# A change to a kernel

A Trainium2 kernel in Tile for eight cores. Each change is traced through the code before it is run; then its result is given, and at the end why.

## The reference

~~~python
import numpy as np
import jax
import jax.numpy as jnp
def _softmax(x, axis=-1):
    return jax.nn.softmax(x, axis=axis)
def _gelu(x):
    return jax.nn.gelu(x, approximate=True)
def _silu(x):
    return jax.nn.silu(x)
def _sigmoid(x):
    return jax.nn.sigmoid(x)
def _layernorm(x, axis=-1, eps=1e-05):
    m = jnp.mean(x, axis=axis, keepdims=True)
    v = jnp.var(x, axis=axis, keepdims=True)
    return (x - m) / jnp.sqrt(v + eps)
def _scatter_add(tgt, idx, src, axis=0):
    return tgt.at[idx].add(src)
def _segment_sum(src, seg, n):
    return jax.ops.segment_sum(src, seg, n)
kernel_name = 'mk_xattn_seq_d1_seqx_r4_30b351'
def setup_float32(seed: int=0):
    np.random.seed(seed)
    _w = jnp.asarray
    def _rec_inputs():
        import jax
        import jax.numpy as jnp
        _rk = jax.random.key(0)
        x = -0.0001233 + 1 * jax.random.normal(jax.random.fold_in(_rk, 1), (128, 128, 320), jnp.float32)
        _lenS = 128 - jax.random.randint(jax.random.fold_in(_rk, 7), (128,), 0, max(1, 128 // 4) + 1, jnp.int32)
        _lenS2 = 128 - jax.random.randint(jax.random.fold_in(_rk, 8), (128,), 0, max(1, 128 // 4) + 1, jnp.int32)
        _ctx_2048P = jax.random.normal(jax.random.fold_in(_rk, 11), (128, 16, 512), jnp.float32)
        _ctx_2048c = jax.random.dirichlet(jax.random.fold_in(_rk, 511), 0.3 * jnp.ones((16,), jnp.float32), (128, 128))
        _ctx_2048t = jnp.einsum('bsk,bkd->bsd', _ctx_2048c, _ctx_2048P)
        _ctx_2048t = _ctx_2048t * jax.lax.rsqrt(jnp.mean(jnp.square(_ctx_2048t)) + 1e-12) * 0.953939
        ctx_2048 = 0.00266749 + 0.998873 * (_ctx_2048t + 0.3 * jax.random.normal(jax.random.fold_in(_rk, 611), (128, 128, 512), jnp.float32))
        return (x, ctx_2048)
    x, ctx_2048 = _rec_inputs()
    def _L0_xattn_setup():
        import jax, jax.numpy as jnp
        import numpy as np
        B, S, C = (2, 1024, 320)
        CA = 512
        HEADS = 20
        HD = C // HEADS
        N_TXT, N_OBJ, N_OTH, N_IP = (77, 4, 4, 16)
        SCALE_OBJ = SCALE_OTH = SCALE_IP = 1.0
        RESCALE = 1.0
        def _heads(x):
            b, l, _ = x.shape
            return x.reshape(b, l, HEADS, HD).transpose(0, 2, 1, 3)
        def _merge(x):
            b, h, l, d = x.shape
            return x.transpose(0, 2, 1, 3).reshape(b, l, h * d)
        def _sdpa(q, k, v):
            scale = 1.0 / np.sqrt(HD).astype(np.float32)
            s = jnp.einsum('bhqd,bhkd->bhqk', q, k) * scale
            p = jax.nn.softmax(s, axis=-1)
            return jnp.einsum('bhqk,bhkd->bhqd', p, v)
        key = jax.random.key(0)
        ks = jax.random.split(key, 16)
        g = lambda k, shp, fan: jax.random.normal(k, shp, jnp.float32) / np.sqrt(fan).astype(np.float32)
        return {'hidden_states': jax.random.normal(ks[0], (B, S, C), jnp.float32), 'encoder_hidden_states': jax.random.normal(ks[1], (B, N_TXT + N_OBJ + N_OTH + N_IP, CA), jnp.float32), 'to_q_w': g(ks[2], (C, C), C), 'to_k_w': g(ks[3], (CA, C), CA), 'to_v_w': g(ks[4], (CA, C), CA), 'to_k_object_w': g(ks[5], (CA, C), CA), 'to_v_object_w': g(ks[6], (CA, C), CA), 'to_k_others_w': g(ks[7], (CA, C), CA), 'to_v_others_w': g(ks[8], (CA, C), CA), 'to_k_ip_w': g(ks[9], (CA, C), CA), 'to_v_ip_w': g(ks[10], (CA, C), CA), 'to_out_w': g(ks[11], (C, C), C), 'to_out_b': jnp.zeros((C,), jnp.float32)}
    _L0_xattn_all = _L0_xattn_setup()
    _L0_xattn_in = {k: v for k, v in _L0_xattn_all.items() if k in ('to_q_w', 'to_k_w', 'to_v_w', 'to_k_object_w', 'to_v_object_w', 'to_k_others_w', 'to_v_others_w', 'to_k_ip_w', 'to_v_ip_w', 'to_out_w', 'to_out_b')}
    del _L0_xattn_all
    return {'x': x, 'ctx_2048': ctx_2048, 'L0_xattn_to_q_w': _L0_xattn_in['to_q_w'], 'L0_xattn_to_k_w': _L0_xattn_in['to_k_w'], 'L0_xattn_to_v_w': _L0_xattn_in['to_v_w'], 'L0_xattn_to_k_object_w': _L0_xattn_in['to_k_object_w'], 'L0_xattn_to_v_object_w': _L0_xattn_in['to_v_object_w'], 'L0_xattn_to_k_others_w': _L0_xattn_in['to_k_others_w'], 'L0_xattn_to_v_others_w': _L0_xattn_in['to_v_others_w'], 'L0_xattn_to_k_ip_w': _L0_xattn_in['to_k_ip_w'], 'L0_xattn_to_v_ip_w': _L0_xattn_in['to_v_ip_w'], 'L0_xattn_to_out_w': _L0_xattn_in['to_out_w'], 'L0_xattn_to_out_b': _L0_xattn_in['to_out_b']}
def reference_float32(x, ctx_2048, L0_xattn_to_q_w, L0_xattn_to_k_w, L0_xattn_to_v_w, L0_xattn_to_k_object_w, L0_xattn_to_v_object_w, L0_xattn_to_k_others_w, L0_xattn_to_v_others_w, L0_xattn_to_k_ip_w, L0_xattn_to_v_ip_w, L0_xattn_to_out_w, L0_xattn_to_out_b):
    import jax
    import jax.numpy as jnp
    def _L0_xattn_ref(hidden_states, encoder_hidden_states, to_q_w, to_k_w, to_v_w, to_k_object_w, to_v_object_w, to_k_others_w, to_v_others_w, to_k_ip_w, to_v_ip_w, to_out_w, to_out_b):
        import jax, jax.numpy as jnp
        import numpy as np
        B, S, C = (2, 1024, 320)
        CA = 512
        HEADS = 20
        HD = C // HEADS
        N_TXT, N_OBJ, N_OTH, N_IP = (77, 4, 4, 16)
        SCALE_OBJ = SCALE_OTH = SCALE_IP = 1.0
        RESCALE = 1.0
        def _heads(x):
            b, l, _ = x.shape
            return x.reshape(b, l, HEADS, HD).transpose(0, 2, 1, 3)
        def _merge(x):
            b, h, l, d = x.shape
            return x.transpose(0, 2, 1, 3).reshape(b, l, h * d)
        def _sdpa(q, k, v):
            scale = 1.0 / np.sqrt(HD).astype(np.float32)
            s = jnp.einsum('bhqd,bhkd->bhqk', q, k) * scale
            p = jax.nn.softmax(s, axis=-1)
            return jnp.einsum('bhqk,bhkd->bhqd', p, v)
        residual = hidden_states
        end = N_TXT
        ehs_txt = encoder_hidden_states[:, :end]
        ehs_obj = encoder_hidden_states[:, end:end + N_OBJ]
        ehs_oth = encoder_hidden_states[:, end + N_OBJ:end + N_OBJ + N_OTH]
        ehs_ip = encoder_hidden_states[:, end + N_OBJ + N_OTH:]
        q = _heads(hidden_states @ to_q_w)
        h_txt = _sdpa(q, _heads(ehs_txt @ to_k_w), _heads(ehs_txt @ to_v_w))
        h_obj = _sdpa(q, _heads(ehs_obj @ to_k_object_w), _heads(ehs_obj @ to_v_object_w))
        h_oth = _sdpa(q, _heads(ehs_oth @ to_k_others_w), _heads(ehs_oth @ to_v_others_w))
        h_ip = _sdpa(q, _heads(ehs_ip @ to_k_ip_w), _heads(ehs_ip @ to_v_ip_w))
        out = _merge(h_txt) + SCALE_OBJ * _merge(h_obj) + SCALE_OTH * _merge(h_oth) + SCALE_IP * _merge(h_ip)
        out = out @ to_out_w + to_out_b
        out = (out + residual) / RESCALE
        return out
    x = _L0_xattn_ref(x, ctx_2048, L0_xattn_to_q_w, L0_xattn_to_k_w, L0_xattn_to_v_w, L0_xattn_to_k_object_w, L0_xattn_to_v_object_w, L0_xattn_to_k_others_w, L0_xattn_to_v_others_w, L0_xattn_to_k_ip_w, L0_xattn_to_v_ip_w, L0_xattn_to_out_w, L0_xattn_to_out_b)
    return x
_drawn_inputs = setup_float32
def setup_float32(seed=0):
    import zlib
    import numpy as np
    out = dict(_drawn_inputs(seed))
    spreads = {'L0_xattn_to_out_b': (0.0, 0.1)}
    factors = {}
    for name, (base, spread) in spreads.items():
        noise = np.random.default_rng([zlib.crc32(name.encode()), seed]).standard_normal(out[name].shape)
        drawn = base * np.exp(spread * noise) if base else spread * noise
        out[name] = jnp.asarray(drawn.astype(out[name].dtype))
    for name, factor in factors.items():
        out[name] = (out[name] * factor).astype(out[name].dtype)
    return out
def setup_inputs():
    return {k: jnp.asarray(v).astype(jnp.bfloat16) for k, v in setup_float32(0).items()}
def reference(**inputs):
    out = reference_float32(**{k: v.astype(jnp.float32) for k, v in inputs.items()})
    return jax.tree.map(lambda v: v.astype(jnp.bfloat16), out)
~~~

## The kernel

This version passes the check below.

~~~python
import contextlib
import itertools
from concourse import mybir, bass
from concourse.libnrt import get_dma_mask_from_physical, logical_to_physical_core_id, PhysicalAddress
from concourse.masks import make_identity
P = 128
BF = mybir.dt.bfloat16
F32 = mybir.dt.float32
AF = mybir.ActivationFunctionType
ALU = mybir.AluOpType
AX = mybir.AxisListType
NB, S, C, CA, H, D = 16, 128, 320, 512, 20, 16
SEGS = [(0, 0, 77, 0), (3, 85, 128, 77)]
NK = 120
PFX = "L0_xattn_to_"
WK = ["k_w", "k_object_w", "k_others_w", "k_ip_w"]
WV = ["v_w", "v_object_w", "v_others_w", "v_ip_w"]
NCHUNK = 8
PER = NB // NCHUNK
NLAND = 4
SEND = 17
BIG = 2.0 ** 90
PE_SUM, PE_RES = 6, 7
SPLIT = 5
TR, OP, LATE = 13, 15, 8
PTB = (3, 3, 3)
MANUAL = {mybir.EngineType.SP, mybir.EngineType.Pool}
def input_shard_spec():
    return {}
def kernel(tc, ins, outs):
    nc = tc.nc
    x, ctx = ins["x"], ins["ctx_2048"]
    out = outs[0]
    ov = out.rearrange("b q c -> q b c")
    w = {k[len(PFX):]: v for k, v in ins.items() if k.startswith(PFX)}
    NG = NB // 4
    keep = contextlib.ExitStack()
    const = keep.enter_context(tc.sbuf_pool(name="const", bufs=1))
    ps = keep.enter_context(tc.psum_pool(name="ps", bufs=2))
    with (
        keep,
        contextlib.ExitStack() as fast,
    ):
        big = fast.enter_context(tc.sbuf_pool(name="big", bufs=1))
        work = fast.enter_context(tc.sbuf_pool(name="work", bufs=2))
        wq = const.tile([P, 6, C], BF, name="wq")
        wkv = [const.tile([P, 4, 2 * C], BF, name=f"wkv{s}") for s in range(4)]
        wo = const.tile([P, 3, C], BF, name="wo")
        bias = const.tile([P, C], BF, name="bias")
        xTs = [big.tile([P, 5, 256], BF, name=f"xT{g}") for g in range(NG)]
        cTs = [big.tile([P, 4, 512], BF, name=f"cT{g}") for g in range(NG)]
        vaug = [big.tile([P, 4, 4, H, D + 1], BF, name=f"vaug{i}") for i in range(2)]
        st = [big.tile([P, 4, H, D + 1], BF, name=f"st{i}") for i in range(2)]
        wide = lambda j: PER * C + 2 * (j % NLAND == NLAND - 1)
        mine = [big.tile([P, wide(j)], BF, name=f"mine{j}") for j in range(NCHUNK)]
        land = [big.tile([P, 7, wide(j)], BF, name=f"land{j}") for j in range(NLAND)]
        ident = const.tile([P, P], BF, name="ident")
        mk = const.tile([P, 4], F32, name="mk")
        me = const.tile([P, 1], F32, name="me")
        mo = const.tile([P, 1], F32, name="mo")
        rsum = const.tile([P, 4 * H], F32, name="rsum")
        esum = const.tile([P, NB, 3], F32, name="esum")
        ones = const.tile([P, 1], BF, name="ones")
        spsum = ps.tile([P, 2, 512], F32, name="s", tag="s")
        pid = nc.sync.partition_id()
        def load_xT(g):
            src = x[bass.ds(pid * NB + 4 * g, 4)].rearrange("b (i t) c -> (b i) (t c)", t=2)
            nc.sync.dma_start_transpose(out=xTs[g][:], in_=src)
        def load_cT(g):
            nc.sync.dma_start_transpose(out=cTs[g][:], in_=ctx[bass.ds(pid * NB + 4 * g, 4)].rearrange("b s c -> (b s) c"))
        def load_xn(g):
            xn = work.tile([P, 4, C], BF, name="xn")
            nc.sync.dma_start(out=xn[:], in_=x[bass.ds(pid * NB + 4 * g, 4)].rearrange("b q c -> q b c"))
            return xn
        def load_k(eng, s):
            eng.dma_start(out=wkv[s][:, :, 0:C], in_=w[WK[s]].rearrange("(k p) c -> p k c", p=P))
        def load_v(eng, s):
            eng.dma_start(out=wkv[s][:, :, C:2 * C], in_=w[WV[s]].rearrange("(k p) c -> p k c", p=P))
        qw, ow = w["q_w"], w["out_w"]
        nc.scalar.dma_start(out=wq[:, 0:2, :], in_=qw[0:256].rearrange("(k p) c -> p k c", p=P))
        nc.scalar.dma_start(out=wq[0:64, 2, :], in_=qw[256:320])
        nc.scalar.dma_start(out=wq[64:128, 3, :], in_=qw[0:64])
        nc.scalar.dma_start(out=wq[:, 4:6, :], in_=qw[64:320].rearrange("(k p) c -> p k c", p=P))
        load_k(nc.scalar, 0)
        load_xT(0)
        cs = const.tile([NB, 8, CA], BF, name="cs")
        nc.sync.dma_start(out=cs[:], in_=ctx[bass.ds(pid * NB, NB), 77:85, :])
        load_cT(0)
        for i in (3, 1, 2):
            load_k(nc.sync, i)
        for i in (1, 2, 0, 3):
            load_v(nc.sync, i)
        load_xT(1)
        junk = const.tile([P, 512], BF, name="junk")
        nc.gpsimd.memset(junk[:], 0.0)
        nc.vector.memset(wq[64:128, 2, :], 0.0)
        nc.vector.memset(wq[0:64, 3, :], 0.0)
        nc.gpsimd.memset(mk[:], 1.0)
        nc.gpsimd.memset(rsum[:], 0.0)
        nc.gpsimd.memset(ones[:], 1.0)
        nc.gpsimd.memset(land[-1][:, :, PER * C:], 0.0)
        nc.gpsimd.memset(mine[-1][:, PER * C:], 0.0)
        nc.gpsimd.affine_select(out=mk[:], in_=mk[:], pattern=[[-32, 4]], compare_op=ALU.is_ge, fill=0.0, base=0, channel_multiplier=1)
        nc.gpsimd.affine_select(out=mk[:], in_=mk[:], pattern=[[32, 4]], compare_op=ALU.is_ge, fill=0.0, base=15, channel_multiplier=-1)
        nc.vector.tensor_reduce(out=me[:], in_=mk[:], axis=AX.X, op=ALU.add)
        nc.vector.tensor_scalar(mo[:], me[:], -1.0, 1.0, ALU.mult, ALU.add)
        make_identity(nc, ident[:])
        nc.vector.memset(vaug[0][:], 0.0)
        nc.vector.memset(st[0][:, :, :, D:D + 1], 1.0)
        nc.vector.memset(st[1][:, :, :, D:D + 1], 1.0)
        nc.gpsimd.memset(vaug[1][:], 0.0)
        def misc(shape, dt=F32):
            return ps.tile(shape, dt, name="m", tag="m")
        def proj(g, zs):
            xT, cT = xTs[g], cTs[g]
            if g not in res:
                q = work.tile([P, 5, 256], BF, name="q")
                ke = work.tile([P, 5, 256], BF, name="ke")
                ko = work.tile([P, 5, 256], BF, name="ko")
                kr = work.tile([P, 3, 512], BF, name="kr")
                res[g] = (q, ke, ko, vaug[g % 2], kr)
            q, ke, ko, va, kr = res[g]
            s1 = st[g % 2]
            nz = len(zs)
            nb, z0 = 2 * nz, zs[0]
            bsl = slice(z0, 4, 3 - nz)
            zsl = slice(z0, z0 + nz)
            csl = slice(128 * z0, 128 * (z0 + nz))
            def keys(t, row, a=0, b=NK):
                if isinstance(row, int):
                    return t[:, row, 0:256].rearrange("p (z s) -> p z s", z=2)[:, zsl, a:b]
                return t[:, row, 0:256].rearrange("p n (z s) -> p n z s", z=2)[:, :, zsl, a:b]
            ks = {0: [(0, 0), (1, 1), (2, 2)], 1: [(3, 2), (4, 3), (5, 4)]}
            cv = cT[:].rearrange("p k (b s) -> p k b s", b=4)
            xv = xT[:].rearrange("p k (b i) -> p k b i", b=4)
            def kvproj(col):
                pk = misc([P, nb, 128])
                for s, a, b, o in SEGS:
                    for k in range(4):
                        nc.tensor.matmul(pk[:, :, o:o + b - a], lhsT=wkv[s][:, k, col:col + 128], rhs=cv[:, k, bsl, a:b],
                                         start=k == 0, stop=k == 3)
                return pk
            def kvhalf(pk, i, col):
                for s, a, b, o in SEGS:
                    for k in range(4):
                        for n in range(2):
                            nc.tensor.matmul(pk[64 * n:64 * n + 64, i, :, o:o + b - a], lhsT=wkv[s][:, k, col:col + 64],
                                             rhs=cv[:, k, 2 * n + z0:2 * n + z0 + nz, a:b], start=k == 0, stop=k == 3)
            for m in range(2):
                pq = misc([P, 2, nb, 64])
                for par in range(2):
                    for n, (kw, kx) in enumerate(ks[par]):
                        nc.tensor.matmul(pq[:, par], lhsT=wq[:, kw, m * 128:m * 128 + 128], rhs=xv[:, kx, bsl, :], start=n == 0, stop=n == 2)
                qv = q[:, 2 * m:2 * m + 2, csl].rearrange("p n (b i t) -> p t (n b) i", b=nz, t=2) if nz == 2 else \
                    q[:, 2 * m:2 * m + 2, csl].rearrange("p n (i t) -> p t n i", t=2)
                nc.scalar.copy(qv, pq[:])
                yield
            pq = misc([P, 2, nz, 64])
            for par in range(2):
                for n, (kw, kx) in enumerate(ks[par]):
                    for h in range(2):
                        nc.tensor.matmul(pq[64 * h:64 * h + 64, par], lhsT=wq[:, kw, 256:320],
                                         rhs=xv[:, kx, 2 * h + z0:2 * h + z0 + nz, :], start=n == 0, stop=n == 2)
            nc.scalar.copy(q[:, 4, csl].rearrange("p (b i t) -> p t b i", b=nz, t=2), pq[:])
            yield
            for m in range(2):
                pk = kvproj(128 * m)
                pv_ = pk[:, :, 0:NK].rearrange("p (n b) s -> p n b s", n=2)
                nc.scalar.activation(keys(ke, slice(2 * m, 2 * m + 2)), pv_, AF.Copy, scale=me[:])
                nc.vector.tensor_scalar(keys(ko, slice(2 * m, 2 * m + 2)), pv_, mo[:], None, ALU.mult)
                yield
            pk = misc([P, 1, nz, 128])
            kvhalf(pk, 0, 256)
            nc.scalar.activation(keys(ke, 4), pk[:, 0, :, 0:NK], AF.Copy, scale=me[:])
            nc.vector.tensor_scalar(keys(ko, 4), pk[:, 0, :, 0:NK], mo[:], None, ALU.mult)
            for dst, src in ((ke, kes), (ko, kos)):
                for m in range(2):
                    nc.gpsimd.tensor_copy(keys(dst, slice(2 * m, 2 * m + 2), NK, P), src[:, m, g, :, zsl, :])
                for n in range(2):
                    rr = slice(64 * n, 64 * n + 64)
                    nc.gpsimd.tensor_copy(keys(dst, 4, NK, P)[rr], src[rr, 2, g, n, zsl, :])
            yield
            pk = misc([P, 1, nz, 128])
            kvhalf(pk, 0, C)
            nc.scalar.copy(keys(kr, 0), pk[:, 0, :, 0:NK])
            yield
            for m in range(2):
                pk = kvproj(384 + 128 * m)
                nc.scalar.copy(kr[:, 1 + m, :].rearrange("p (n z s) -> p n z s", n=2, z=2)[:, :, zsl, 0:NK],
                               pk[:, :, 0:NK].rearrange("p (n b) s -> p n b s", n=2))
                yield
            for z in zs:
                tv = misc([P, 5, 128], BF)
                nc.tensor.transpose(tv[0:NK, 0], kr[:, 0, z * 128:z * 128 + NK], ident[:])
                for n in range(2):
                    c0 = (2 * n + z) * 128
                    for m in range(2):
                        nc.tensor.transpose(tv[0:NK, 1 + 2 * n + m], kr[:, 1 + m, c0:c0 + NK], ident[:])
                nc.vector.tensor_copy(s1[0:NK, z:4:2, 0:4, 0:D], tv[0:NK, 0].rearrange("p (b h d) -> p b h d", b=2, d=D))
                nc.vector.tensor_copy(s1[0:NK, z:4:2, 4:H, 0:D], tv[0:NK, 1:5].rearrange("p (b m) (h d) -> p b (m h) d", b=2, d=D))
                if z == zs[-1]:
                    if zs[0] == 0:
                        for s in (1, 2):
                            nc.sync.dma_start(out=vaug[g % 2][NK + 4 * (s - 1):NK + 4 * s, :, s],
                                              in_=vdram[:, :, :].rearrange("(s t b) h d -> s t b h d", s=2, t=4)[s - 1, :, 4 * g:4 * g + 4])
                    for s, a, b, o in SEGS:
                        nc.sync.dma_start(out=va[o:o + b - a, bsl, s], in_=s1[o:o + b - a, bsl])
                yield
        kes = const.tile([P, 3, NG, 2, 2, 8], BF, name="kes")
        kos = const.tile([P, 3, NG, 2, 2, 8], BF, name="kos")
        vsp = const.tile([P, H, D + 1], BF, name="vsp")
        vdram = nc.dram_tensor("vdram", [P, H, D + 1], BF)
        def specials():
            csT = const.tile([P, 4, P], BF, name="csT")
            tc_ = misc([P, 4, 8, NB], BF)
            for k in range(4):
                for t in range(8):
                    nc.tensor.transpose(tc_[:, k, t], cs[:, t, 128 * k:128 * k + 128], ident[0:NB, 0:NB])
            nc.vector.tensor_copy(csT[:], tc_[:].rearrange("p k t b -> p k (t b)"))
            yield
            pk = misc([P, 3, 8, NB])
            for m in range(3):
                for i in range(2):
                    for k in range(4):
                        for n in ((0,) if m < 2 else (0, 1)):
                            rr = slice(0, 128) if m < 2 else slice(64 * n, 64 * n + 64)
                            nc.tensor.matmul(pk[rr, m, 4 * i:4 * i + 4], lhsT=wkv[1 + i][:, k, 128 * m:min(128 * m + 128, C)],
                                             rhs=csT[:, k, 64 * i:64 * i + 64], start=k == 0, stop=k == 3)
            for dst, msk in ((kes, me), (kos, mo)):
                nc.vector.tensor_scalar(dst[:].rearrange("p m g n z s -> p m (g n z) s"), pk[:].rearrange("p m s b -> p m b s"), msk[:], None, ALU.mult)
            yield
            pw = misc([P, C])
            for k in range(4):
                for i in range(2):
                    nc.tensor.matmul(pw[64 * i:64 * i + 64], lhsT=csT[:, k, 64 * i:64 * i + 64], rhs=wkv[1 + i][:, k, C:2 * C],
                                     start=k == 0, stop=k == 3)
            nc.vector.memset(vsp[:, :, D:D + 1], 1.0)
            nc.vector.tensor_copy(vsp[:, :, 0:D], pw[:].rearrange("p (h d) -> p h d", d=D))
            nc.sync.dma_start(out=vdram[:, :, :], in_=vsp[:])
            yield
        res, pts, xbs, ots, ons, tps = {}, {}, {}, {}, {}, {}
        def s_unit(t, u):
            g, p, n = t // 4, t // 2, t % 2
            z = p % 2
            b = z + 2 * n
            q, ke, ko, va, _ = res[g]
            if u == 1:
                return
            us = (2,) if u == 2 else (0, 1)
            w_ = 256 if u == 2 else 512
            sps = {v: ps.tile([P, 2, 512], F32, name="s", tag="s") for v in us}
            c0 = z * 128
            for m in ((2,) if u == 2 else (0, 1)):
                for e, kk in enumerate((ke, ko)):
                    for v in us:
                        for i in range(2):
                            r = 2 * (n if u == 2 else v) + i
                            rr = slice(32 * r, 32 * r + 32)
                            row = 4 if u == 2 else 2 * m + n
                            cc0 = (2 * (m % 2) + e) * 128
                            nc.tensor.matmul(sps[v][:, i, cc0:cc0 + 128], lhsT=kk[rr, row, c0:c0 + 128],
                                             rhs=q[rr, row, c0:c0 + 128], start=True, stop=True, tile_position=(32 * r, 0))
            for v in us:
                pt = work.tile([P, 2, w_], BF, name=f"pt{v}", bufs=PTB[v])
                nc.scalar.activation(pt[:], sps[v][:, :, 0:w_], AF.Exp, scale=0.25, accum_out=esum[:, t, v:v + 1])
                pts[t, v] = pt
        def pv(t, gi):
            g, p, n = t // 4, t // 2, t % 2
            b = p % 2 + 2 * n
            va = res[g][3]
            if gi == 0:
                ons[p, n] = (work.tile([P, 4, C], BF, name="on", bufs=4), work.tile([P, 4 * H], F32, name="rl", bufs=4))
            on, rl = ons[p, n]
            h0, nh = ((0, 7), (7, 7), (14, 6))[gi]
            tg = "m" if t >= NB - 2 and gi == 1 else "o"
            o = ps.tile([P, 7, 4, D + 1], F32, name=tg, tag=tg)
            for j in range(nh):
                h = h0 + j
                m, r, e = h // 8, (h % 8) // 2, h % 2
                pt = pts[t, 2 if m == 2 else r // 2]
                cc0 = (2 * (m % 2) + e) * 128
                nc.tensor.matmul(o[:, j], lhsT=pt[:, r % 2, cc0:cc0 + 128], rhs=va[:, b, :, h, :], start=True, stop=True)
            rv = rl[:, 4 * h0:4 * (h0 + nh)].rearrange("p (h s) -> p h s", s=4)
            nc.vector.reciprocal(rv, o[:, 0:nh, :, D])
            nc.vector.tensor_tensor(on[:].rearrange("p s (h d) -> p h s d", d=D)[:, h0:h0 + nh],
                                    o[:, 0:nh, :, 0:D], rv.unsqueeze(3).to_broadcast([P, nh, 4, D]), ALU.mult)
            if gi == 2 and t < NB - 1:
                nc.gpsimd.tensor_tensor(rsum[:], rsum[:], rl[:], ALU.add)
            elif gi == 2:
                tot = work.tile([P, 3], F32, name="tot", bufs=1)
                for i, part in enumerate((esum[:].rearrange("p b u -> p (b u)"), rsum[:], rl[:])):
                    nc.vector.tensor_reduce(out=tot[:, i:i + 1], in_=part, axis=AX.X, op=ALU.add)
                nc.vector.tensor_tensor(tot[:, 0:1], tot[:, 0:1], tot[:, 1:2], ALU.add)
                nc.vector.tensor_tensor(mine[-1][:, PER * C:PER * C + 1], tot[:, 0:1], tot[:, 2:3], ALU.add)
            if gi == 2 and p < PE_SUM:
                t2 = work.tile([P, 2, C], BF, name="t2")
                nc.gpsimd.tensor_tensor(t2[:], on[:, 0:2], on[:, 2:4], ALU.add)
                os_ = work.tile([P, 1, C], BF, name="os", bufs=4)
                nc.gpsimd.tensor_tensor(os_[:, 0], t2[:, 0], t2[:, 1], ALU.add)
                ons[p, n] = (os_, rl)
        def trans(p):
            ot = work.tile([P, 5, 128], BF, name="ot")
            tp = misc([P, 5, 128], BF)
            for n in range(2):
                src = ons[p, n][0]
                for m in range(2):
                    nc.tensor.transpose(tp[:, 2 * n + m], src[:, 0, m * 128:m * 128 + 128], ident[:])
                nc.tensor.transpose(tp[64 * n:64 * n + 64, 4], src[:, 0, 256:320], ident[:])
            nc.vector.tensor_copy(ot[:], tp[:])
            ots[p] = ot
        def trans_sum(p, n):
            if n == 0:
                ots[p] = work.tile([P, 5, 128], BF, name="ot")
            ot, src = ots[p], ons[p, n][0]
            tp = ps.tile([P, 4, 128], F32, name="s", tag="s")
            for m in range(3):
                w_ = 128 if m < 2 else 64
                dst = tp[:, m] if m < 2 else tp[64 * n:64 * n + 64, 2]
                for k in range(4):
                    nc.tensor.matmul(dst, lhsT=src[:, k, m * 128:m * 128 + w_], rhs=ident[:], start=k == 0, stop=k == 3)
            nc.scalar.copy(ot[:, 2 * n:2 * n + 2], tp[:, 0:2])
            nc.scalar.copy(ot[64 * n:64 * n + 64, 4], tp[64 * n:64 * n + 64, 2])
        def oproj(p, ns=(0, 1)):
            g, z = divmod(p, 2)
            ot = ots[p]
            if len(ns) == 2:
                pos = [misc([P, C]) for n in ns]
                for n in ns:
                    nc.tensor.matmul(pos[n][:], lhsT=ot[:, 2 * n], rhs=wo[:, 0], start=True, stop=False)
                    nc.tensor.matmul(pos[n][:], lhsT=ot[:, 2 * n + 1], rhs=wo[:, 1], start=False, stop=False)
                for n in ns:
                    rr = slice(64 * n, 64 * n + 64)
                    nc.tensor.matmul(pos[n][:], lhsT=ot[rr, 4], rhs=wo[rr, 2], start=False, stop=True)
                for n in ns:
                    nc.vector.tensor_tensor(mine[p][:, n * C:n * C + C], pos[n][:], xbs[g][1][:, z + 2 * n], ALU.add)
                return
            for n in ns:
                po = misc([P, C])
                rr = slice(64 * n, 64 * n + 64)
                if p >= PE_RES:
                    nc.tensor.matmul(po[:], lhsT=ident[:], rhs=xbs[g][0][:, z + 2 * n], start=True, stop=False)
                    nc.tensor.matmul(po[:], lhsT=ident[:], rhs=bias[:], start=False, stop=False)
                nc.tensor.matmul(po[:], lhsT=ot[:, 2 * n], rhs=wo[:, 0], start=p < PE_RES, stop=False)
                nc.tensor.matmul(po[:], lhsT=ot[:, 2 * n + 1], rhs=wo[:, 1], start=False, stop=False)
                nc.tensor.matmul(po[:], lhsT=ot[rr, 4], rhs=wo[rr, 2], start=False, stop=True)
                dst = mine[p][:, n * C:n * C + C]
                if p < PE_RES:
                    nc.vector.tensor_tensor(dst, po[:], xbs[g][1][:, z + 2 * n], ALU.add)
                else:
                    nc.scalar.copy(dst, po[:])
        def residual_load(g):
            xbs[g] = (load_xn(g), work.tile([P, 4, C], F32, name="xb"))
        def residual(g, z):
            xn, xb = xbs[g]
            nc.gpsimd.tensor_tensor(xb[:, z:z + 3:2], xn[:, z:z + 3:2], bias[:].unsqueeze(1).to_broadcast([P, 2, C]), ALU.add)
        def obatches(r, j):
            b0 = r * NB + 4 * (j // 2) + j % 2
            return ov[:, b0:b0 + 3:2, :]
        def oothers(j, n):
            return out.rearrange("(r b) q c -> q r b c", r=8)[:, 1:8, 4 * (j // 2) + j % 2 + 2 * n, :]
        ENG = [mybir.EngineType.Pool, mybir.EngineType.SP]
        units = [(j, n) for j in range(NCHUNK) for n in ((None,) if j < SPLIT else (0, 1))]
        first_half = sum(j < NLAND for j, n in units)
        def part(j, n):
            i = units.index((j, n))
            cols = slice(0, PER * C) if n is None else slice(n * C, n * C + C + 2 * n * (j == NCHUNK - 1))
            return i - first_half * (j >= NLAND), cols
        def own(j, ns=(0, 1)):
            sl = slice(ns[0], ns[-1] + 1)
            nc.sync.dma_start(out=obatches(0, j)[:, sl], in_=mine[j][:, 0:PER * C].rearrange("p (n c) -> p n c", c=C)[:, sl])
        def send(cc, j, first, n=None):
            k, cols = part(j, n)
            for arm in tc.SwitchCoreId(ENG, n=256):
                r = arm.logical % 8
                if r == 0:
                    if first:
                        cc.wait_entry_barrier(synchronizes=[])
                    if n is None:
                        own(j)
                else:
                    ph = logical_to_physical_core_id(arm.logical - r, arm.pa.node_id, trn_type="TRN2")
                    pa = PhysicalAddress.from_phys(ph)
                    mask = get_dma_mask_from_physical(arm.pa.phys, ph)
                    cc.remote_dma(land[j % NLAND][:, r - 1, cols], mine[j][:, cols], remote_sem=cc.sems[k],
                                  pid=pa.pnc, routing_id=pa.rid, dma_engine_mask=mask)
        def store(cc, j, n=None):
            k, cols = part(j, n)
            l = land[j % NLAND]
            for arm in tc.SwitchCoreId(ENG, n=256):
                if arm.logical % 8 == 0:
                    cc.wait_inc(cc.sems[k], 80, acquire=[l[:, :, cols]])
                    for i in range(2) if n is None else (n,):
                        nc.sync.dma_start(out=oothers(j, i), in_=l[:, :, i * C:i * C + C])
                    if n == 0 and j > SPLIT:
                        own(j - 1)
                    if n == 1 and j == NCHUNK - 1:
                        own(j, (0,))
                        own(j, (1,))
        NP = 2 * NG
        todo = {}
        def at(i, f, *a):
            todo.setdefault(i, []).append((f, a))
        for t in range(NB):
            b = 3 * t
            for u in range(3):
                at(b + u, s_unit, t, u)
                at(b + 3 + u, pv, t, u)
        for p in range(NP):
            b = 6 * p
            if p < PE_RES:
                at(b + 4, residual, p // 2, p % 2)
            if p < PE_SUM:
                at(b + TR, trans, p)
                at(b + OP, oproj, p)
            else:
                for n in range(2):
                    at(b + 3 * n + LATE, trans_sum, p, n)
                    at(b + 3 * n + LATE + 1, oproj, p, (n,))
        last = max(todo)
        sched = tc.manual_schedule(engines=MANUAL)
        sched.__enter__()
        def warm(n):
            for _ in range(n):
                nc.tensor.matmul(spsum[:, 0, :], lhsT=junk[:, 0:128], rhs=junk[:], start=True, stop=True)
        warm(14)
        spec = specials()
        halves = [proj(0, (z,)) for z in range(2)]
        def take(z, n):
            for _ in range(n):
                next(halves[z])
        take(0, 1)
        warm(4)
        take(0, 1)
        next(spec)
        warm(4)
        take(0, 1)
        warm(4)
        take(0, 2)
        next(spec)
        take(0, 1)
        next(spec)
        load_cT(1)
        take(0, 4)
        nc.sync.dma_start(out=wo[:, 0:2, :], in_=ow[0:256].rearrange("(k p) c -> p k c", p=P))
        nc.sync.dma_start(out=wo[0:64, 2, :], in_=ow[256:320])
        nc.sync.dma_start(out=wo[64:128, 2, :], in_=ow[256:320])
        nc.sync.dma_start(out=bias[:], in_=w["out_b"][:].unsqueeze(0).to_broadcast([P, C]))
        def gather(cc, j, first):
            if j < SPLIT:
                i = 6 * j + (SEND if j < PE_SUM else LATE + 4)
                at(i, send, cc, j, first)
                at(i + (3 if j < SPLIT - 1 else 1), store, cc, j)
            else:
                for n in range(2):
                    i = 6 * j + (LATE + 1 + 3 * n if j >= PE_SUM else OP + 1 + n)
                    at(i, send, cc, j, first, n)
                    at(i, store, cc, j, n)
        feed = iter(())
        def run(lo, hi):
            nonlocal feed
            for i in range(lo, hi):
                if i == 0:
                    feed = itertools.chain(halves[1], proj(1, (0, 1)))
                if i == 12:
                    feed = proj(2, (0, 1))
                if i in (2, 6):
                    g = 2 + i // 6
                    load_xT(g)
                    load_cT(g)
                    residual_load(g - 2)
                if i == 24:
                    feed = itertools.chain(proj(3, (0,)), proj(3, (1,)))
                if i % 12 == 6 and 12 < i < 12 * NG - 12:
                    residual_load(i // 12 + 1)
                n = {0: 4, 1: 4, 2: 4}.get(i, 1)
                for f, a in todo.get(i, ()):
                    f(*a)
                for _ in range(n):
                    next(feed, None)
        cut = 6 * (NLAND - 1) + SEND + 4
        assert cut <= 6 * NLAND + SEND
        run(0, 12)
        for g in range(NG):
            nc.gpsimd.tensor_copy(land[0][0:1, 0, g:g + 1], xTs[g][0:1, 4, 0:1])
            nc.gpsimd.tensor_copy(land[0][0:1, 0, 8 + g:9 + g], cTs[g][0:1, 3, 0:1])
        with tc.collective(replica_groups=[list(range(8))], shared_outs=[l[:] for l in land], sems=NLAND, alternate_barrier_sems=True) as cc:
            for j in range(NLAND):
                gather(cc, j, j == 0)
            run(12, cut)
        with tc.collective(replica_groups=[list(range(8))], shared_outs=[l[:] for l in land], sems=len(units) - first_half, alternate_barrier_sems=True) as cc:
            for j in range(NLAND, NCHUNK):
                gather(cc, j, j == NLAND)
            run(cut, last + 1)
        sched.__exit__(None, None, None)
        tsum = ps.tile([1, 8], F32, name="m", tag="m")
        nc.tensor.matmul(tsum[:, 0:1], lhsT=ones[:], rhs=mine[-1][:, PER * C:PER * C + 1], start=True, stop=True)
        nc.tensor.matmul(tsum[:, 1:8], lhsT=ones[:], rhs=land[-1][:, :, PER * C], start=True, stop=True)
        good = const.tile([1, 8], F32, name="good")
        fine = const.tile([1, 1], F32, name="fine")
        nc.vector.tensor_scalar(good[:], tsum[:], BIG, None, ALU.is_le)
        nc.vector.tensor_reduce(out=fine[:], in_=good[:], axis=AX.X, op=ALU.min)
        fine = nc.values_load(fine[:].bitcast(mybir.dt.int32), min_val=0, max_val=0x3F800000)
        fast.close()
        fb = keep.enter_context(tc.sbuf_pool(name="fb", bufs=1))
        with tc.If(fine == 0):
            exact(nc, tc, fb, ps, x, ctx, out, wq, wkv, wo, bias, ident, me, mo)
def exact(nc, tc, fb, ps, x, ctx, out, wq, wkv, wo, bias, ident, me, mo):
    segs = [(0, 77), (77, 81), (81, 85), (85, 128)]
    cm = fb.tile([P, 4, 4, P], BF, name="cm")
    nc.vector.memset(cm[:], 0.0)
    def misc(shape, dt=F32):
        return ps.tile(shape, dt, name="m", tag="m")
    with tc.For_i(0, 8 * NB) as b:
        xn = fb.tile([P, C], BF, name="xn")
        cn = fb.tile([P, CA], BF, name="cn")
        nc.sync.dma_start(out=xn[:], in_=x[bass.ds(b, 1)].rearrange("b q c -> q (b c)"))
        nc.sync.dma_start(out=cn[:], in_=ctx[bass.ds(b, 1)].rearrange("b s c -> s (b c)"))
        tp = misc([P, 8, P], BF)
        width = (P, P, C - 2 * P)
        for m, w_ in enumerate(width):
            nc.tensor.transpose(tp[0:w_, m], xn[:, P * m:P * m + w_], ident[:])
        for k in range(4):
            nc.tensor.transpose(tp[:, 3 + k], cn[:, P * k:P * k + P], ident[:])
        xT = fb.tile([P, 3, P], BF, name="xT")
        cT = fb.tile([P, 4, P], BF, name="cT")
        nc.vector.tensor_copy(xT[:, 0:2], tp[:, 0:2])
        nc.vector.tensor_copy(xT[0:64, 2], tp[0:64, 2])
        nc.vector.tensor_copy(cT[:], tp[:, 3:7])
        for s, (a, e) in enumerate(segs):
            nc.vector.tensor_copy(cm[:, s, :, a:e], cT[:, :, a:e])
        q = fb.tile([P, 3, P], BF, name="q")
        kk = [fb.tile([P, 3, P], BF, name=f"kk{i}") for i in range(2)]
        for m, w_ in enumerate(width):
            pq = misc([P, 2, P])
            for k, h_ in enumerate(width):
                nc.tensor.matmul(pq[0:w_, 0], lhsT=wq[0:h_, k, P * m:P * m + w_], rhs=xT[0:h_, k], start=k == 0, stop=k == 2)
            for s, (a, e) in enumerate(segs):
                for k in range(4):
                    nc.tensor.matmul(pq[0:w_, 1, a:e], lhsT=wkv[s][:, k, P * m:P * m + w_], rhs=cT[:, k, a:e], start=k == 0, stop=k == 3)
            nc.vector.tensor_copy(q[0:w_, m], pq[0:w_, 0])
            for i, msk in enumerate((me, mo)):
                nc.vector.tensor_scalar(kk[i][0:w_, m], pq[0:w_, 1], msk[0:w_], None, ALU.mult)
        pv = misc([P, C])
        for i, (s, k) in enumerate(itertools.product(range(4), range(4))):
            nc.tensor.matmul(pv[:], lhsT=cm[:, s, k], rhs=wkv[s][:, k, C:2 * C], start=i == 0, stop=i == 15)
        vn = fb.tile([P, C], BF, name="vn")
        nc.vector.tensor_copy(vn[:], pv[:])
        on = fb.tile([P, C], BF, name="on")
        for u, (ms, v) in enumerate((((0, 1), 0), ((0, 1), 1), ((2,), 0))):
            G = 2 * len(ms)
            sp = ps.tile([P, 2, 512], F32, name="s", tag="s")
            for m in ms:
                for e in range(2):
                    for i in range(2):
                        r = 2 * v + i
                        rr = slice(32 * r, 32 * r + 32)
                        c0 = (2 * (m % 2) + e) * P
                        nc.tensor.matmul(sp[:, i, c0:c0 + P], lhsT=q[rr, m], rhs=kk[e][rr, m], start=True, stop=True, tile_position=(32 * r, 0))
            sv = sp[:, :, 0:G * P].rearrange("p i (g k) -> p i g k", k=P)
            mx = fb.tile([P, 2, G, 4], F32, name=f"mx{u}")
            den = fb.tile([P, 2, G, 4], F32, name=f"den{u}")
            ex = fb.tile([P, 2, G, P], F32, name=f"ex{u}")
            pn = fb.tile([P, 2, G, P], BF, name=f"pn{u}")
            for s, (a, e) in enumerate(segs):
                nc.vector.tensor_reduce(out=mx[:, :, :, s], in_=sv[:, :, :, a:e], axis=AX.X, op=ALU.max)
                for i in range(2):
                    nc.vector.tensor_tensor(ex[:, i, :, a:e], sv[:, i, :, a:e], mx[:, i, :, s:s + 1].to_broadcast([P, G, e - a]), ALU.subtract)
            nc.scalar.activation(ex[:], ex[:], AF.Exp, scale=0.25)
            for s, (a, e) in enumerate(segs):
                nc.vector.tensor_reduce(out=den[:, :, :, s], in_=ex[:, :, :, a:e], axis=AX.X, op=ALU.add)
            nc.vector.reciprocal(den[:], den[:])
            for s, (a, e) in enumerate(segs):
                for i in range(2):
                    nc.vector.tensor_tensor(pn[:, i, :, a:e], ex[:, i, :, a:e], den[:, i, :, s:s + 1].to_broadcast([P, G, e - a]), ALU.mult)
            pt = ps.tile([P, 2 * G, P], BF, name="s", tag="s")
            for i in range(2):
                for h in range(G):
                    nc.tensor.transpose(pt[:, G * i + h], pn[:, i, h], ident[:])
            pb = fb.tile([P, 2 * G, P], BF, name=f"pb{u}")
            nc.vector.tensor_copy(pb[:], pt[:])
            po = misc([P, 2 * G, D])
            for i in range(2):
                for h in range(G):
                    head = 8 * ms[h // 2] + 2 * (2 * v + i) + h % 2
                    nc.tensor.matmul(po[:, G * i + h], lhsT=pb[:, G * i + h], rhs=vn[:, D * head:D * head + D], start=True, stop=True)
                    nc.vector.tensor_copy(on[:, D * head:D * head + D], po[:, G * i + h])
        tq = misc([P, 3, P], BF)
        oT = fb.tile([P, 3, P], BF, name="oT")
        for m, w_ in enumerate(width):
            nc.tensor.transpose(tq[0:w_, m], on[:, P * m:P * m + w_], ident[:])
            nc.vector.tensor_copy(oT[0:w_, m], tq[0:w_, m])
        py = misc([P, C])
        for k, h_ in enumerate(width):
            nc.tensor.matmul(py[:], lhsT=oT[0:h_, k], rhs=wo[0:h_, k], start=k == 0, stop=k == 2)
        xb = fb.tile([P, C], F32, name="xb")
        y = fb.tile([P, C], BF, name="y")
        nc.vector.tensor_tensor(xb[:], xn[:], bias[:], ALU.add)
        nc.vector.tensor_tensor(y[:], py[:], xb[:], ALU.add)
        nc.sync.dma_start(out=out[bass.ds(b, 1)].rearrange("b q c -> q (b c)"), in_=y[:])
~~~

## The check

Each version is built for the chip and then run in the instruction-level simulator with its race detector on. The run must end, and the outputs must be finite and agree with the reference within bounds. A version can fail by a data race, a semaphore race, a deadlock, NaN or inf, wrong values, a read of memory that it has not written, or a refusal by the build. The simulator fills memory that was never written with NaN and refuses most reads of bytes that still belong to an earlier tile. Tile gives a tile its slot at its first write; tiles of one tag take their slots in the order in which the code first writes them, while other ready work may be reordered; a deadlock over slots is found when the kernel is built. The race detector takes semaphore waits and drains, with what follows from them, as order. Queue order serves between TensorE's matmuls and transposes, except in the row-tile case below; on another engine it does not order a compute instruction's write after an earlier compute instruction's read, whatever the distance. It also counts as data races, when nothing orders them, two engines on one PSUM bank and 32-partition quadrant, reads included; two matmuls from different row tiles of one tiling mode into one bank and quadrant; and two Pool instructions in which different Q7 cores both read or both write the same 16 partitions, the cores being counted from each operand's start partition. A wait on an engine's compute instruction covers its earlier compute instructions. Most reads of SBUF or PSUM bytes last written under another tensor's name are refused, padding included.

## Change 1, to the kernel above

~~~diff
--- before.py
+++ after.py
@@ -438,9 +438,11 @@
         take(0, 2)
         next(spec)
         take(0, 1)
+        take(1, 3)
+        take(1, 3)
         next(spec)
+        take(0, 4)
         load_cT(1)
-        take(0, 4)
         nc.sync.dma_start(out=wo[:, 0:2, :], in_=ow[0:256].rearrange("(k p) c -> p k c", p=P))
         nc.sync.dma_start(out=wo[0:64, 2, :], in_=ow[256:320])
         nc.sync.dma_start(out=wo[64:128, 2, :], in_=ow[256:320])
@@ -472,7 +474,7 @@
                     feed = itertools.chain(proj(3, (0,)), proj(3, (1,)))
                 if i % 12 == 6 and 12 < i < 12 * NG - 12:
                     residual_load(i // 12 + 1)
-                n = {0: 4, 1: 4, 2: 4}.get(i, 1)
+                n = {0: 2, 1: 2}.get(i, 1)
                 for f, a in todo.get(i, ()):
                     f(*a)
                 for _ in range(n):
~~~

### Trace

1. The hunks, in order.
- Hunk 1a inserts two `take(1, 3)` calls between the sixth segment of half 0 and the third `next(spec)`. They touch `q`, `ke`, `ko` of `res[0]`, tag "m" PSUM, `kes`/`kos` and `wkv`.
- Hunk 1b moves `load_cT(1)` behind `take(0, 4)` on the SP queue. It touches `cTs[1]`, `vaug[0]` and `vdram`.
- Hunk 2 changes the feed counts from `{0: 4, 1: 4, 2: 4}` to `{0: 2, 1: 2}`, default 1. It touches how many segments of `halves[1]` and `proj(1, (0, 1))` are traced before i = 12.

2. Yields of `proj(g, (z,))`: two from the q loop, one for q row 4, two from the key loop, one for the key half with the `kes` copies, one for `kr` row 0, two for `kr[:, 1 + m]`, one for the single z. The total is 10. `proj(g, (0, 1))` has two z trips, so 11.

3. Do the early takes read something unwritten? `take(1, 3)` twice runs segments 1 to 6 of half 1. `res[0]` exists since `take(0, 1)`, so the same tiles are used, at columns 128..255 and z = 1. Segment 6 reads `kes`/`kos`, written by the second `next(spec)`, which is traced earlier. `xTs[0]`, `cTs[0]` and `wkv` are loaded earlier on the queues. The question closes there.

4. Do the "m" slots deadlock? Each segment makes its `misc` tile, fills it and evacuates it before its yield. The suspended generators hold no PSUM tile that a later segment must still read, so bufs=2 suffices.

5. Does the SP order form a cycle? The new order is the `vdram` write, the `vdram` reads and SEGS DMAs into `vaug[0]`, then `load_cT(1)`. The SEGS DMAs wait for `s1`, which comes from half 0 and needs only `cTs[0]`. Nothing before `load_cT(1)` needs `cTs[1]`; its first reader is `proj(1)` from i = 2. Pool's copies read only what the second spec segment writes. There is no cycle. The third spec segment still precedes segment 10 of half 0, which reads `vdram`.

6. Is the feed exhausted before it is replaced? In the passing code, i = 0, 1, 2 give 12 and i = 3..11 give 9, which is 21 = 10 + 11, an exact fit.
In the new code half 1 has 10 - 6 = 4 left. Trip i = 0 runs 2 and i = 1 runs 2, which finishes half 1. Trips i = 2..11 give one each, so 10 segments of `proj(1, (0, 1))`. Required are 11.
At i = 12 the line `feed = proj(2, (0, 1))` runs before the `next` loop, so the suspended generator is dropped with one segment untraced.

7. What is in the lost segment? It is the z = 1 trip: the transposes into `tv`, both copies into `s1`, and, under `if z == zs[-1]`, the two `vdram` DMAs and both SEGS DMAs into `va`. For g = 1, `vaug[1]` therefore gets no value at all, including its ones column `D`. Its only write before g = 1's reads is `nc.gpsimd.memset(vaug[1][:], 0.0)`. So these bytes are written, and the read is no fault of unwritten memory.

8. What reads it? `s_unit(4, 0)` at i = 12 finds q, ke and ko complete. `pv(4, 0)` at i = 15 uses `va[:, b, :, h, :]`, all zeros. `proj(3)`, which next fills `vaug[1]`, starts only at i = 24, and its DMAs come in its late segments.
With finite exponentials, o = 0 in every column, and `nc.vector.reciprocal(rv, o[:, 0:nh, :, D])` takes 1/0 = inf. The `tensor_tensor` multiply computes 0 × inf = NaN into `on`. This is certain on every schedule and every core.

9. Could the fallback hide it? `rsum` becomes inf, the total exceeds `BIG`, `good` is 0 and `tc.If(fine == 0)` runs `exact`, which rewrites all 128 batches. If non-finite intermediates were tolerated, finite outputs could result. NaN still passes through `on`, `os`, `trans`, `oproj` and `mine` long before that, and is stored to the output. Whether the simulator stops at the first non-finite value is not in the printed lines, so this leaves a small way to pass.

10. The remaining segments: `proj(2)` gets i = 12..23, 12 slots for 11. `proj(3)` halves need 20 from i = 24, and the count per trip there is unchanged. Neither is altered.

11. Weighing: the reordering itself closes. The feed is one segment short, so group 1's values stay zero and a reciprocal of zero gives inf, then NaN. The forecast is a non-finite value on the way, with rescue by the `exact` branch as the only doubt.

Verdict before the run: it produces NaN or inf (chance of passing: 7 in 100).

### Result

The version produced NaN or inf.

~~~text
concourse.bass_interp.WorkerFailure: Worker process crashed during simulation: 1 (exit code 1), 2 (exit code 1), 3 (exit code 1), 4 (exit code 1), 5 (exit code 1), 6 (exit code 1), 7 (exit code 1), 8 (exit code 1)
Worker 1 raised bass_rust.NonfiniteError: rl_1049 has 57344 nonfinite elements, 100%
(The other workers' errors are in this exception's `raised`, and on stderr.)
~~~

## Trying a fix

Steps 6 to 8 found this. The reciprocal fills `rl` (`rl_1049`) with inf, and the multiply's broadcast `rv` view reads P × 7 × 4 × D = 57344 elements, all nonfinite. A repair can supply the missing fifteenth segment before `i == 12`; trip 2 restores the old remainder of nine.

~~~diff
--- before.py
+++ after.py
@@ -475,5 +475,5 @@
                 if i % 12 == 6 and 12 < i < 12 * NG - 12:
                     residual_load(i // 12 + 1)
-                n = {0: 2, 1: 2}.get(i, 1)
+                n = {0: 2, 1: 2, 2: 2}.get(i, 1)
                 for f, a in todo.get(i, ()):
                     f(*a)
~~~

Trips 0 to 2 now run 6 segments and trips 3 to 11 run 9, together 15 = 4 + 11, so `vaug[1]` is filled before `pv(4, 0)`. From trip 3 on the traced order equals the passing kernel's. No tile or slot is added. The remaining risk is a race in the early takes or the moved `load_cT(1)`, which the NaN may have hidden; it weighs little. Chance of passing: 93 in 100.

The patched version passed the check.

The run confirms that a fifteenth segment before `i == 12` ends the non-finite `rl`, and that the early takes and the moved `load_cT(1)` pass with it; neither was run alone, nor was the patched version run on a chip. The patch cures the fault: `vaug[1]` gets its values and no order is added. It gives up only the default count at trip 2. The feeds set at 12 and 24 need no mending.

## Why change 1 failed

The rule comes from the code: each line that replaces `feed` drops whatever the old feed has not yet traced, and nothing reports it. The trips before such a line must therefore make at least as many `next` calls as segments are left. Before the change the counts fitted exactly, with no spare trip, so moving six segments out allowed the trips to give up six calls; the change took away seven.

If 1/0 is also inf on a chip, `rsum` is inf there, the `BIG` test fails, and `exact` rewrites all 128 batches (not run). That fallback would then give the values on a chip, and only the checker objects, to the non-finite intermediate.

The trace in hindsight. Step 6 decided it and holds: 14 segments run against 15 needed. Steps 7 and 8 hold too, on what the lost segment contains and on the zeros that reach the reciprocal. Step 9 left open whether the simulator stops at a non-finite intermediate. The message settles it: the run ends at `rl`, before the `exact` branch can act. The closings of steps 3 to 5, on the early takes, the "m" slots and the SP order, are borne out by the patched version, which keeps that order.

To carry over. When a change moves generator segments out of a counted feed, recount the segments left against the trips before each line that replaces `feed`, and see what the dropped segment writes. Where a fallback covers non-finite values, the simulator may still stop at the first one.
